# A change to a kernel

A Trainium2 kernel in raw Bass. Each change is traced through the code before it is run; then its result is given, and at the end why.

## The inputs

From the reference program:

~~~python
kernel_name = 'mk_gnn_resnorm_d2_gnn_r32_08b7fe'
_drawn_inputs = setup_inputs
def setup_inputs(seed: int=0):
    np.random.seed(seed)
    _w = jnp.asarray
    def _rec_inputs():
        import jax
        import jax.numpy as jnp
        _gk = jax.random.key(seed)
        x = -0.0002117 + 1 * jax.random.normal(jax.random.fold_in(_gk, 1), (3125, 256), jnp.float32)
        src = jax.random.randint(jax.random.fold_in(_gk, 2), (50000,), 0, 3125, jnp.int32)
        dst = jnp.minimum((3125 * jax.random.uniform(jax.random.fold_in(_gk, 3), (50000,)) ** 2.0).astype(jnp.int32), 99999)
        _o = jnp.argsort(dst, stable=True)
        src = src[_o]
        dst = dst[_o]
        edge_weight = jax.random.uniform(jax.random.fold_in(_gk, 12), (50000,), jnp.float32, 0.0, 1)
        return (x, src, dst, edge_weight)
    x, src, dst, edge_weight = _rec_inputs()
    def _L0_gnn_setup():
        import jax, jax.numpy as jnp
        import numpy as np
        N_NODES = 3125
        N_EDGES = 50000
        IN_FEATS = 256
        OUT_FEATS = 256
        key = jax.random.key(seed)
        k_h, k_norm, k_w, k_b, k_src, k_dst = jax.random.split(key, 6)
        stdv = 1.0 / np.sqrt(OUT_FEATS)
        return {'h': jax.random.normal(k_h, (N_NODES, IN_FEATS), dtype=jnp.float32), 'sym_norm': jax.random.uniform(k_norm, (N_EDGES,), dtype=jnp.float32), 'W': jax.random.uniform(k_w, (IN_FEATS, OUT_FEATS), dtype=jnp.float32, minval=-stdv, maxval=stdv), 'b': jax.random.uniform(k_b, (OUT_FEATS,), dtype=jnp.float32, minval=-stdv, maxval=stdv), 'src': jax.random.randint(k_src, (N_EDGES,), 0, N_NODES, dtype=jnp.int32), 'dst': jax.random.randint(k_dst, (N_EDGES,), 0, N_NODES, dtype=jnp.int32)}
    _L0_gnn_all = _L0_gnn_setup()
    _L0_gnn_in = {k: v for k, v in _L0_gnn_all.items() if k in ('W', 'b')}
    del _L0_gnn_all
    def _L1_gnn_setup():
        import jax, jax.numpy as jnp
        import numpy as np
        N_NODES = 50000
        N_EDGES = 25000
        HIDDEN = 256
        K_HOP = 3
        key = jax.random.key(seed)
        k1, k2, k3, k4 = jax.random.split(key, 4)
        x = jax.random.normal(k1, (N_NODES, HIDDEN), dtype=jnp.float32)
        W = jax.random.normal(k2, (K_HOP, HIDDEN, HIDDEN), dtype=jnp.float32) / jnp.sqrt(HIDDEN).astype(jnp.float32)
        b = jnp.zeros((K_HOP, HIDDEN), dtype=jnp.float32)
        src = jax.random.randint(k3, (N_EDGES,), 0, N_NODES, dtype=jnp.int32)
        dst = jax.random.randint(k4, (N_EDGES,), 0, N_NODES, dtype=jnp.int32)
        return {'x': x, 'W': W, 'b': b, 'src': src, 'dst': dst}
    _L1_gnn_all = _L1_gnn_setup()
    _L1_gnn_in = {k: v for k, v in _L1_gnn_all.items() if k in ('W', 'b')}
    del _L1_gnn_all
    return {'x': x, 'src': src, 'dst': dst, 'edge_weight': edge_weight, 'L0_gnn_W': _L0_gnn_in['W'], 'L0_gnn_b': _L0_gnn_in['b'], 'L1_gnn_W': _L1_gnn_in['W'], 'L1_gnn_b': _L1_gnn_in['b']}
def setup_inputs(seed=0):
    import zlib
    import numpy as np
    out = dict(_drawn_inputs(seed))
    spreads = {'L1_gnn_b': (0.0, 0.1)}
    factors = {'L0_gnn_b': 2.893}
    for name, (base, spread) in spreads.items():
        noise = np.random.default_rng([zlib.crc32(name.encode()), seed]).standard_normal(out[name].shape)
        drawn = base * np.exp(spread * noise) if base else spread * noise
        out[name] = jnp.asarray(drawn.astype(out[name].dtype))
    for name, factor in factors.items():
        out[name] = (out[name] * factor).astype(out[name].dtype)
    return out
~~~

## The kernel

This version passes the check below. Parts that the changes do not touch are left out, as marked.

~~~python
import concourse.bass as bass
from concourse import mybir
from contextlib import ExitStack
F32 = mybir.dt.float32
F16 = mybir.dt.float16
BF16 = mybir.dt.bfloat16
I32 = mybir.dt.int32
ALU = mybir.AluOpType
ACT = mybir.ActivationFunctionType
AX = mybir.AxisListType
P = 128
N, D, E = 3125, 256, 50000
HOPS = 3
NT = -(-N // P)
NLAST = N - (NT - 1) * P
NPAD = NT * P
HALVES = D // P
PARTS = 3
BC = 2
UB = 4
UC = UB * BC
NU = -(-E // (P * UC))
CH = NU * UC
SETS = 2
NPAIRS = NU // 2
assert NU == 2 * NPAIRS + 1
NB = NU * UB
W = 64
WB = 32
WA = 16
ND = 1536
GC = 512
GD = ND // GC
AW = ND + WA
ACCW = NPAD + W
MN = NT * WA
LEAD = 9
DENSE_UNITS = 9
HOP_UNITS = 15
FIRST = NU - HOP_UNITS
EVACS = (4, 7, DENSE_UNITS)
CHOOSE = 3
TAILS = {9: (0, 4), 10: (4, 8), 11: (8, 12), 12: (12, 16), 13: (16, 20), 14: (20, 22)}
REST = 22
DEGREES = {8: (0, 8), 10: (8, 16), 12: (16, 20), 13: (20, 22)}
SCALED = [*DEGREES.values(), (REST, NT)]
PADU = 2
HEAD = 21
PAD_DST = 8000
EXACT = 256.0
def settled(i):
    return max([hi for u, (lo, hi) in [*TAILS.items(), *DEGREES.items()] if u <= i], default=0)
SPREAD = 16
EPS = 1e-5
def gnn_program(nc, x, src_c, dst_c, wt_c, dst_r, w0, b0, w1, b1, out):
    ctx = ExitStack()
    with ctx:
        def sb(name, shape, dt):
            return ctx.enter_context(nc.sbuf_tensor(name, shape, dt))
        def ps(name, shape):
            return ctx.enter_context(nc.psum_tensor(name, shape, F32))
        def sem(name):
            return ctx.enter_context(nc.semaphore(name))
        stat_d = nc.dram_tensor("stat_d", (2, CH), F32).ap()
        x1_d = nc.dram_tensor("x1_d", (NPAD, D), F32).ap()
        hp_d = [nc.dram_tensor(f"hp_d{i}", (NPAD, PARTS * D), BF16).ap() for i in range(2)]
        src = sb("src", [P, CH + PADU * UC], I32)
        dst_i = sb("dst_i", [P, CH], I32)
        dst = sb("dst", [P, CH], F32)
        dloc = sb("dloc", [P, CH], F32)
        dsel_all = sb("dsel_all", [P, CH + PADU * UC], F32)
        dsel = dsel_all[:, 0:CH]
        tmp = sb("tmp", [P, CH], F32)
        edge_mem = sb("edge_mem", [P, 8 * D], F32)
        edge_tab = edge_mem[:, 0:NU * 5 * UC].rearrange("p (u i c) -> p u i c", i=5, c=UC)
        unit_tabs = [sb(f"unit_tab{p}", [P, 5, UC], F32) for p in range(SETS)]
        KEY, SRCR, LOC, WT, SRCT = range(5)
        srow = sb("srow", [NB // BC, 2, BC * BC], F32)
        stat = sb("stat", [P, 2, CH], F32)
        gbase = sb("gbase", [P, NB], F32)
        gtab = sb("gtab", [P, UB + NB + PADU * UB], I32)
        uidx = sb("uidx", [P, NB], F32)
        upto = sb("upto", [P, NB], F32)
        wstep = sb("wstep", [P, NB], F32)
        bt0 = sb("bt0", [P, NB], F32)
        scf = sb("scf", [P, 6], F32)
        scal = sb("scal", [P, 3], I32)
        thr = sb("thr", [P, 2], F32)
        iotm = sb("iotm", [P, MN], F16)
        iotr = sb("iotr", [P, P], BF16)
        iotw = sb("iotw", [P, W], F32)
        zeros = sb("zeros", [P, GC], BF16)
        ones = sb("ones", [P, P], F32)
        zcol = sb("zcol", [P, 1], F32)
        epsc = sb("epsc", [P, 1], F32)
        W0 = sb("W0", [P, HALVES, D], F32)
        W1 = sb("W1", [P, HOPS, HALVES, D], F32)
        ones_h = sb("ones_h", [P, P], BF16)
        b0s = sb("b0s", [1, D], F32)
        b0p = sb("b0p", [1, PARTS, D], BF16)
        b1s = sb("b1s", [P, HOPS, D], F32)
        A = sb("A", [P, NT, AW], BF16)
        hp = sb("hp", [P, NT, PARTS, D], BF16)
        acc = sb("acc", [P, HALVES, ACCW], F32)
        rows = sb("rows", [P, UC, PARTS * D], BF16)
        rows_f = rows[:, :, :].bitcast(F32)
        stage = sb("stage", [P, SETS * UC], I32)
        hot_1 = sb("hot_1", [P, UC, W], BF16)
        hp_flat = hp[:, :, :, :].rearrange("p q k d -> p (q k d)")
        at = [0]
        def in_hp(shape, dt):
            size = 1
            for n in shape[1:]:
                size *= n
            size *= 2 if dt in (F32, I32) else 1
            view = hp_flat[0:shape[0], at[0]:at[0] + size]
            at[0] += size
            return view if dt is BF16 else view.bitcast(dt)
        RD = BC * BC * P
        itmp = in_hp([P, CH], I32)
        wt = in_hp([P, CH], F32)
        drow_i = in_hp([NB // BC, RD], I32)
        drow = in_hp([NB // BC, RD], F32)
        prelude, at[0] = at[0], 0
        hot_m = in_hp([P, UC, MN], BF16).rearrange("p (k m) -> p k m", k=UC)
        hot_r = [in_hp([P, UC, P], BF16).rearrange("p (k m) -> p k m", k=UC) for _ in range(SETS)]
        assert prelude <= at[0]
        hot_q = [in_hp([P, UC, NT], BF16).rearrange("p (k m) -> p k m", k=UC) for _ in range(SETS)]
        hot_w = [in_hp([P, UC, W], F32).rearrange("p (k m) -> p k m", k=UC) for _ in range(SETS)]
        share_a = in_hp([P, UC, MN], BF16).rearrange("p (k m) -> p k m", k=UC)
        srcq = in_hp([P, CH], F32)
        cbase = in_hp([P, CH], F32)
        cloc = in_hp([P, CH], F32)
        atab = in_hp([P, UC + CH], I32)
        bt1 = in_hp([P, NB], F32)
        need = in_hp([P, NB], F32)
        rows_2 = in_hp([P, UC, D], F32).rearrange("p (k d) -> p k d", k=UC)
        def row_slot(p, k):
            return rows_2[:, k, :] if p else rows_f[:, k, 0:D]
        norm = sb("norm", [P, 2, NT], F32)
        ring = sb("ring", [P, ACCW], F32)
        indeg = ring[0:1, :]
        viol = sb("viol", [P, 1], F32)
        xp = ring[:, 0:4 * D].rearrange("p (k d) -> p k d", k=4)
        vv = ring[:, 4 * D:8 * D].rearrange("p (k d) -> p k d", k=4)
        xin = ring[:, 8 * D:12 * D].rearrange("p (k d) -> p k d", k=4)
        res = ring[:, 4 * D:12 * D].rearrange("p (k d) -> p k d", k=8)
        xr = edge_mem[:, 0:4 * D].rearrange("p (k d) -> p k d", k=4)
        xp_mid = edge_mem[:, 0:4 * D].rearrange("p (k d) -> p k d", k=4)
        vv_mid = edge_mem[:, 4 * D:8 * D].rearrange("p (k d) -> p k d", k=4)
        def xp_of(f):
            return xp_mid if 0 < f < HOPS else xp
        def vv_of(f):
            return vv_mid if 0 < f < HOPS else vv
        bst = sb("bst", [P, 4, 6], F32)
        mv = sb("mv", [P, 4, 2], F32)
        sd = sb("sd", [P, 4], F32)
        rs = sb("rs", [P, 4], F32)
        psA = [ps(f"psA{i}", [P, 2 * GC]) for i in range(2)]
        psG = ps("psG", [P, GC])
        psH = ps("psH", [P, GC])
        psW = [ps(f"psW{i}", [P, GC]) for i in range(2)]
        hist = psH[:, 0:NT]
        def share_bank(f, i):
            return psG if i == 0 else psH
        def share(f, b):
            at = (b % 2) * HALVES * W
            bank = share_bank(f, b // 2) if f or b < 2 else psW[b - 2]
            return bank[:, at:at + HALVES * W].rearrange("p (h d) -> p h d", h=HALVES)
        def share_deg(f, b):
            at = 2 * HALVES * W + (b % 2) * W
            return share_bank(f, b // 2)[0:1, at:at + W]
        s_in = sem("s_in")
        s_inr = sem("s_inr")
        s_src = sem("s_src")
        s_wts = sem("s_wts")
        s_need = sem("s_need")
        s_iota = sem("s_iota")
        s_const = sem("s_const")
        s_hist = sem("s_hist")
        s_srow = sem("s_srow")
        s_sd = sem("s_sd")
        s_st = sem("s_st")
        s_scal = sem("s_scal")
        s_dve = sem("s_dve")
        s_tick = sem("s_tick")
        s_viol = sem("s_viol")
        s_vsum = sem("s_vsum")
        s_deg = sem("s_deg")
        s_norm = sem("s_norm")
        s_bld = sem("s_bld")
        s_clear = sem("s_clear")
        s_eq = sem("s_eq")
        s_unit = sem("s_unit")
        s_evac = sem("s_evac")
        s_adda = sem("s_adda")
        s_csum = sem("s_csum")
        s_ind = sem("s_ind")
        s_xr = sem("s_xr")
        s_turn = sem("s_turn")
        s_b0 = sem("s_b0")
        def phase_sems(f):
            first, last, name = f == 0, f == HOPS, f"f{f}"
            def only(use, what):
                return sem(f"{name}_{what}") if use else None
            return {
                "landed": [[sem(f"{name}_landed{p}_{b}") for b in range(UB)] for p in range(SETS)] if first
                else [sem(f"{name}_landed{b}") for b in range(UB)],
                "staged": sem(f"{name}_staged"),
                "hot": sem(f"{name}_hot"),
                "done": sem(f"{name}_done"),
                "added": sem(f"{name}_added"),
                "round": sem(f"{name}_round"),
                "lin": sem(f"{name}_lin"),
                "nrm": sem(f"{name}_nrm"),
                "clear": only(not first, "clear"),
                "degs": only(f == 1, "degs"),
                "dense": only(not first, "dense"),
                "aggr": only(not first, "aggr"),
                "xin": [sem(f"{name}_xin{k}") for k in range(8 if last else 4)] if first or last else None,
                "out": [sem(f"{name}_out{k}") for k in range(4)] if first or last else None,
                "free": only(first or last, "free"),
                "var": only(first or last, "var"),
                "std": only(first or last, "std"),
                "vhi": only(not last, "vhi"),
                "rem": only(not last, "rem"),
                "mid": only(not last, "mid"),
                "low": only(not last, "low"),
                "hpd": only(not last, "hpd"),
            }
        S = [phase_sems(f) for f in range(HOPS + 1)]
        EARLY = {
            "landed": [sem(f"early_landed{b}") for b in range(UB)],
            "staged": sem("early_staged"),
            "hot": sem("early_hot"),
            "done": sem("early_done"),
            "added": sem("early_added"),
            "degs": sem("early_degs"),
        }
        def tile_rows(t):
            return NLAST if t == NT - 1 else P
        def even_parts(t):
            even = tile_rows(t) // SPREAD * SPREAD
            return [r for r in ((0, even), (even, tile_rows(t))) if r[0] < r[1]]
        def rounds_of(eng):
            return eng.value_load(scal[0:1, 0:1], min_val=1, max_val=NPAD // WA + 1)
        def build_pairs_of(eng):
            return eng.value_load(scal[0:1, 1:2], min_val=1, max_val=NPAIRS)
        def extra_rounds_of(eng):
            return eng.value_load(scal[0:1, 2:3], min_val=0, max_val=NPAD // WA + 1)
        def first_block_loops(eng, unit, ahead=None, after_build=None, after=None):
            eng.wait_ge(s_scal, 1)
            rounds = rounds_of(eng)
            nbp = build_pairs_of(eng)
            nbu = 2 * nbp + 1
            def pair(m, j, build):
                for p in (1, 0):
                    u = 2 * m + 2 - p
                    use = j * NPAIRS + m if p else j * (NPAIRS + 1) + m + 1
                    unit(u, p, use, j * NU + u, j * nbu + u if build else None)
            with eng.Fori(0, rounds) as j:
                if ahead:
                    ahead(j)
                unit(0, 0, j * (NPAIRS + 1), j * NU, j * nbu)
                with eng.Fori(0, nbp) as m:
                    pair(m, j, True)
                if after_build:
                    after_build(j * nbu + nbu, nbu)
                with eng.If(nbp < NPAIRS):
                    with eng.Fori(nbp, NPAIRS) as m:
                        pair(m, j, False)
                if after:
                    after(j * NU + NU)
        def free_at(first, q, b):
            return q * UB + UB + b + 1 if first else q * UB + b + 1
        def build_bank(b):
            return psA[b % 2][:, :].rearrange("p (c m) -> p c m", c=BC)[:, :, 0:MN]
        def col_sum(g):
            return (psA[1][0:1, 0:GC], psA[1][0:1, GC:2 * GC], psG[0:1, 0:GC])[g]
        def lin_bank(f, t):
            return psA[1][:, (t % 2) * GC:(t % 2) * GC + D] if f else psW[t % 2][:, 0:D]
        def turned(lo, hi):
            return psA[0][:, lo:hi]
        def psD(g, h):
            return psA[g][:, h * GC:(h + 1) * GC] if g < 2 else psW[h][:, :]
        OPEN0, CLOSE0 = 11, 4
        PER0 = OPEN0 + CLOSE0
        CLEARS = 3
        ADDA = 1 + (UB - 1) * BC
        block = ctx.enter_context(nc.Block())
        @block.sync
        def _(sp):
            sp.dma_start(drow_i[:, :], dst_r).then_inc(s_inr, 16)
            sp.dma_start(src[:, 0:CH], src_c).then_inc(s_src, 16)
            sp.dma_start(dst_i[:, :], dst_c).then_inc(s_in, 16)
            sp.dma_start(wt[:, :], wt_c).then_inc(s_in, 16)
            sp.wait_ge(s_srow, 1)
            sp.dma_start(stat_d.rearrange("k (p j) -> p k j", j=BC * BC), srow[:, :, :]).then_inc(s_sd, 16)
            sp.wait_ge(s_sd, 16)
            sp.dma_start(stat[:, :, :], stat_d.unsqueeze(0).to_broadcast([P, 2, CH])).then_inc(s_st, 16)
            sp.dma_start(W0[:, :, :], w0.rearrange("(h p) n -> p h n", p=P)).then_inc(s_wts, 16)
            sp.dma_start(W1[:, :, :, :], w1.rearrange("k (h p) n -> p k h n", p=P)).then_inc(s_wts, 16)
            sp.dma_start(b0s[:, :], b0.unsqueeze(0)).then_inc(s_wts, 16)
            sp.dma_start(b1s[:, :, :], b1.unsqueeze(0).to_broadcast([P, HOPS, D])).then_inc(s_wts, 16)
            for f in range(HOPS + 1):
                s = S[f]
                last = f == HOPS
                source = x if f == 0 else x1_d
                slots = res if last else xin
                depth = slots.shape[1]
                def load(t):
                    k, n = t % depth, P if last else tile_rows(t)
                    if t >= depth:
                        sp.wait_ge(s["free"], t - depth + 1)
                    if t == NT - 1 and f == 0:
                        sp.wait_ge(s_const, 2)
                    sp.dma_start(slots[0:n, k, :], source[t * P:t * P + n, :]).then_inc(s["xin"][k], 16)
                if f == 0 or last:
                    for t in range(depth - 1):
                        load(t)
                for step in range(NT + 3):
                    t = step
                    if (f == 0 or last) and t < NT:
                        if t + depth - 1 < NT:
                            load(t + depth - 1)
                        if f == 0:
                            sp.wait_ge(s_xr, t + 1)
                            sp.dma_start(x1_d[t * P:(t + 1) * P, :], xr[:, t % 4, :]).then_inc(s["out"][t % 4], 16)
                        else:
                            sp.wait_ge(s["nrm"], t + 1)
                            for lo, hi in even_parts(t):
                                sp.dma_start(out[t * P + lo:t * P + hi, :],
                                             xp[lo:hi, t % 4, :]).then_inc(s["out"][t % 4], 16)
                    t = step - 3
                    if not last and t >= 0:
                        sp.wait_ge(s["low"], t + 1)
                        sp.dma_start(hp_d[f % 2][t * P:(t + 1) * P, :],
                                     hp[:, t, :, :].rearrange("p k d -> p (k d)")).then_inc(s["hpd"], 16)
                if f == 0 or last:
                    for k in range(4):
                        stored = sum(len(even_parts(t)) if last else 1 for t in range(k, NT, 4))
                        sp.wait_ge(s["out"][k], 16 * stored)
                if not last:
                    sp.wait_ge(s["hpd"], 16 * NT)
        @block.gpsimd
        def _(pool):
            pool.iota(iotm[:, :], [[1, MN]], base=0, channel_multiplier=0,
                      allow_small_or_imprecise_dtypes=True).then_inc(s_iota, 1)
            pool.iota(iotr[:, :], [[1, P]], base=0, channel_multiplier=0,
                      allow_small_or_imprecise_dtypes=True).then_inc(s_iota, 1)
            pool.iota(iotw[:, :], [[1, W]], base=0, channel_multiplier=0,
                      allow_small_or_imprecise_dtypes=True).then_inc(s_iota, 1)
            pool.iota(uidx[:, :], [[1, NU], [0, UB]], base=0, channel_multiplier=0,
                      allow_small_or_imprecise_dtypes=True).then_inc(s_iota, 1)
            pool.iota(upto[:, UB:], [[2, NPAIRS], [0, 2 * UB]], base=3, channel_multiplier=0,
                      allow_small_or_imprecise_dtypes=True).then_inc(s_iota, 1)
            def gather_unit(p, q, j):
                for b in range(UB):
                    pool.wait_ge(S[0]["staged"], (q + SETS * j) * UB + b + 1)
                    pool.sem_inc(s_tick, 1)
                    for c in range(BC):
                        k = b * BC + c
                        at = p * UC + k
                        pool.indirect_dma_start(row_slot(p, k), None, x,
                                                bass.IndirectOffsetOnAxis(ap=stage[:, at:at + 1], axis=0)
                                                ).then_inc(S[0]["landed"][p][b], 16)
            for p in range(SETS):
                gather_unit(p, p, 0)
            pool.wait_ge(s_wts, 64)
            rest = vv[0:1, 0, :]
            nc.gpsimd.tensor_copy(b0p[:, 0, :], b0s[:, :]).then_inc(s_b0, 1)
            pool.wait_ge(s_b0, 1)
            nc.gpsimd.tensor_tensor(rest, b0s[:, :], b0p[:, 0, :], ALU.subtract).then_inc(s_b0, 1)
            pool.wait_ge(s_b0, 2)
            nc.gpsimd.tensor_copy(b0p[:, 1, :], rest).then_inc(s_b0, 1)
            pool.wait_ge(s_b0, 3)
            nc.gpsimd.tensor_tensor(b0p[:, 2, :], rest, b0p[:, 1, :], ALU.subtract).then_inc(s_b0, 1)
            steps = [0, *range(FIRST, NU + 1)]
            for lo, hi in zip(steps, steps[1:]):
                pool.memset(need[:, lo * UB:hi * UB], float(settled(lo - FIRST) * P)).then_inc(s_need, 1)
            pool.wait_ge(s_scal, 1)
            with pool.Fori(0, rounds_of(pool)) as j:
                with pool.If(j > 0):
                    for p in range(SETS):
                        gather_unit(p, j * NU + p, j)
                gather_unit(0, j * NU + 2, j)
                with pool.Fori(1, NPAIRS) as m:
                    gather_unit(1, j * NU + 2 * m + 1, j)
                    gather_unit(0, j * NU + 2 * m + 2, j)
            for t in range(NT):
                pool.wait_ge(S[0]["nrm"], t + 1)
                if t >= 4:
                    pool.wait_ge(S[0]["out"][t % 4], 16 * (t // 4))
                if t >= 2:
                    pool.wait_ge(S[0]["low"], t - 1)
                nc.gpsimd.tensor_tensor(xr[:, t % 4, :], xp[:, t % 4, :], b1s[:, HOPS - 1, :],
                                        ALU.add).then_inc(s_xr, 1)
                done = t * P
# ... lines 399 to 408 left out
                def hop_gather(r, k, column):
                    pool.indirect_dma_start(rows[:, k, :], None, hp_d[(f - 1) % 2],
                                            bass.IndirectOffsetOnAxis(ap=column, axis=0)
                                            ).then_inc(r["landed"][k // BC], 16)
# ... lines 413 to 434 left out
        def _(act):
# ... lines 436 to 438 left out
            nc.scalar.copy(acc[:, :, :].rearrange("p h n -> p (h n)"),
                           zcol[:, 0:1].to_broadcast([P, HALVES * ACCW])).then_inc(S[0]["added"], 1)
            def evacuate(b, n):
                act.wait_ge(s_bld, n + 1 + UB)
                act.wait_ge(s_adda, n * BC + 1)
                slot = b * BC
                nc.scalar.copy(share_a[:, slot:slot + BC, :], build_bank(b)).then_inc(s_evac, 1)
            def stage_block(u, p, b):
                at = p * UC + b * BC
                nc.scalar.copy(stage[:, at:at + BC],
                               src[:, bass.ds(u * UC + b * BC, BC)]).then_inc(S[0]["staged"], 1)
            def first_unit(u, p, use, q, qb):
                for b in range(UB):
                    if qb is not None:
                        evacuate(b, qb * UB + b)
                    act.wait_ge(S[0]["done"], (q + SETS) * UB + b + 1)
                    stage_block(u + SETS, p, b)
            def clear():
                for bank in (psG, *psW):
                    nc.scalar.copy(bank[:, :], zcol[:, 0:1].to_broadcast([P, GC])).then_inc(s_clear, 1)
            def open_round(j):
                with act.If(j > 0):
# ... lines 461 to 480 left out
            def tail(f, steps):
# ... lines 482 to 484 left out
                for t in steps:
# ... lines 486 to 490 left out
                    if not last and 0 <= a < NT:
                        act.wait_ge(s["nrm"], a + 1)
                        if a >= 4:
                            act.wait_ge(s["low"], a - 3)
# ... lines 495 to 506 left out
            for f in range(1, HOPS + 1):
                s = S[f]
                def stage_early(i, b):
                    nc.scalar.copy(stage[:, b * BC:(b + 1) * BC],
                                   src[:, bass.ds(i * UC + b * BC, BC)]).then_inc(EARLY["staged"], 1)
# ... lines 512 to 523 left out
                for t in range(NT + 2):
                    for g, (lo, hi) in enumerate(SCALED):
                        if f == 1 and lo == t:
                            act.wait_ge(s_deg, g + 2)
                            nc.scalar.activation(norm[:, 1, lo:hi], norm[:, 1, lo:hi], ACT.Sqrt).then_inc(s_norm, 1)
                    tail(f, [t])
        @block.vector
        def _(dve):
            chain = [0]
            def start(ins):
                chain[0] += 1
                ins.then_inc(s_dve, 1)
                return chain[0]
            def link(ins):
                dve.wait_ge(s_dve, start(ins))
# ... lines 539 to 542 left out
            def v(name, *args, **kw):
                link(ops[name](*args, **kw))
            def by_unit(tab):
                return tab[:, :].rearrange("p (u c) -> p u c", c=UC)
            def column(i):
                return edge_tab[:, :, i, :]
            def per_chunk(tab):
                return tab[:, :].unsqueeze(2).to_broadcast([P, NB, BC])
            def per_block(tab):
                return tab[:, :].rearrange("p (b c) -> p b c", c=BC)
# ... lines 553 to 566 left out
            rows_v = drow[:, :].rearrange("p (j e) -> p j e", j=BC * BC)
            v("red", srow[:, 0, :], rows_v, axis=AX.X, op=ALU.min)
            even = itmp[0:NB // BC, 0:BC * BC]
            v("cp", even, srow[:, 0, :])
# ... lines 571 to 585 left out
            dve.wait_ge(s_iota, 5)
            v("red", gbase[:, :], per_block(stat[:, 0, :]), axis=AX.X, op=ALU.min)
            v("cp", cbase[:, :], stat[:, 0, :])
            v("stt", bt1[:, :], gbase[:, :], float(ND), upto[:, :], ALU.is_lt, ALU.mult)
# ... lines 590 to 610 left out
            def open_block(j):
                with dve.If(j > 0):
                    run_chain(S[0]["round"], j * PER0, close_first)
                run_chain(S[0]["round"], j * PER0 + CLOSE0, open_first)
                dve.wait_ge(s_clear, j * CLEARS + CLEARS)
                dve.sem_inc(s_tick, 1)
            def run_chain(chained, done, steps):
                for i, make in enumerate(steps):
                    make().then_inc(chained, 1)
                    dve.wait_ge(chained, done + i + 1)
                dve.sem_inc(s_tick, 1)
            vec = nc.vector
            open_first = [
# ... lines 624 to 626 left out
                lambda: vec.tensor_tensor(cloc[:, :], dst[:, :], cbase[:, :], ALU.subtract),
                lambda: vec.tensor_scalar(atab[:, UC:], cbase[:, :], float(ND), None, ALU.min),
                lambda: vec.scalar_tensor_tensor(column(KEY), by_unit(srcq), float(WA), by_unit(cloc),
                                                 ALU.mult, ALU.add),
# ... lines 631 to 636 left out
            close_first = [
                lambda: vec.tensor_tensor(gbase[:, :], gbase[:, :], wstep[:, :], ALU.add),
                lambda: vec.tensor_scalar(gbase[:, :], gbase[:, :], float(NPAD), None, ALU.min),
                lambda: vec.tensor_scalar(cbase[:, :], cbase[:, :], float(WA), float(NPAD), ALU.add, ALU.min),
                lambda: vec.memset(column(SRCT), -1.0),
            ]
            assert (len(open_first), len(close_first)) == (OPEN0, CLOSE0)
            def starts(tab, at, n, most):
                _, regs = nc.values_load_multi_w_load_instructions(
                    tab[0:1, bass.ds(at, n)], engines=[mybir.EngineType.DVE], min_val=0, max_val=most,
                    skip_runtime_bounds_check_because="the starts are clamped to it")
                return regs
            def add_gather(b, gst, q, width):
                dve.wait_ge(S[0]["done"], q * UB + SETS * UB + (1 if b < 2 else b) + 1)
                dve.wait_ge(S[0]["added"], q * UB + b + 1)
                win = acc[:, :, bass.ds(gst[b], width)]
                vec.tensor_tensor(win, win, share(0, b)[:, :, 0:width], ALU.add).then_inc(S[0]["added"], 1)
            def add_build(b, c, ast, n):
                if c == 0:
                    dve.wait_ge(s_evac, n + 3)
                dve.wait_ge(s_adda, n * BC + c + ADDA)
                win = A[:, :, bass.ds(ast[b * BC + c], WA)]
                vec.tensor_tensor(win, win, share_a[:, b * BC + c, :].rearrange("p (q d) -> p q d", d=WA),
                                  ALU.add).then_inc(s_adda, 1)
            def first_unit(u, p, use, q, qb):
                s = S[0]
                first = isinstance(u, int)
                width = W if qb is None else WB
                unit_tab = unit_tabs[p]
# ... lines 666 to 672 left out
                def gather_add(b):
                    if adds:
                        add_gather(b, gst, q - 1, width)
                def build_add(b, c):
                    if builds:
                        add_build(b, c, ast, (qb - 1) * UB + b)
# ... lines 679 to 684 left out
                    def spread(i, n):
                        return unit_tab[:, i, c0:c0 + BC].unsqueeze(2).to_broadcast([P, BC, n])
# ... lines 687 to 715 left out
            def close_build(qb, nbu):
                ast = starts(atab, nbu * UC, UC, ND)
                for b in range(UB):
                    for c in range(BC):
                        add_build(b, c, ast, (qb - 1) * UB + b)
            def first_close(q):
                gst = starts(gtab, NU * UB, UB, NPAD)
                for b in range(UB):
                    add_gather(b, gst, q - 1, W)
# ... lines 725 to 734 left out
            v("stt", bt1[:, :], bt1[:, :], float(ND), bt0[:, :], ALU.is_ge, ALU.mult)
            v("red", scf[:, 2:3], bt1[:, :], axis=AX.X, op=ALU.min)
            v("ts", scf[:, 2:3], scf[:, 2:3], float(NU - 1), float(FIRST), ALU.add, ALU.is_ge)
            def choose_path():
                dve.wait_ge(s_vsum, 1)
                v("ts", thr[:, 1:2], psH[:, P:P + 1], 0.0, None, ALU.is_equal)
                v("ts", thr[:, 0:1], thr[:, 1:2], float(ND), None, ALU.mult)
                v("tt", scf[:, 2:3], scf[:, 2:3], thr[:, 1:2], ALU.mult)
                v("stt", scf[:, 2:3], scf[:, 0:1], 1.0, scf[:, 2:3], ALU.is_equal, ALU.mult)
                v("tt", scf[:, 2:3], scf[:, 2:3], scf[:, 3:4], ALU.mult)
                v("ts", scf[:, 2:3], scf[:, 2:3], -1.0, 1.0, ALU.mult, ALU.add)
                v("tt", scf[:, 2:3], scf[:, 2:3], scf[:, 0:1], ALU.mult)
                vec.tensor_copy(scal[:, 2:3], scf[:, 2:3]).then_inc(s_scal, 1)
            def tail(f, steps):
# ... lines 749 to 752 left out
                for step in steps:
                    t = step
                    if t < NT:
# ... lines 756 to 763 left out
                        if f == 0:
                            dve.wait_ge(s["xin"][k], 16 * (t // 4 + 1))
                            vec.scalar_tensor_tensor(xp[:, k, :], psW[t % 2][:, 0:D], 0.0, xin[:, k, :],
                                                     ALU.max, ALU.add).then_inc(s["free"], 1)
                        elif last:
# ... lines 769 to 771 left out
                        else:
                            vec.scalar_tensor_tensor(xp[:, k, :], lin_bank(f, t), norm[:, 1, t:t + 1],
                                                     b1s[:, f - 1, :], ALU.mult, ALU.add).then_inc(s["nrm"], 1)
                    k, kb = t % 4, (t - 1) % 4
                    before = normed and 1 <= t < NT + 1
# ... lines 777 to 782 left out
                    if before:
                        dve.wait_ge(s_dve, inverse)
                        vec.tensor_scalar(xp[:, kb, :], xp[:, kb, :], mv[:, kb, 0:1], rs[:, kb:kb + 1],
                                          ALU.subtract, ALU.mult).then_inc(s["nrm"], 1)
                    if normed and t < NT:
                        dve.wait_ge(s_dve, stats)
# ... lines 789 to 802 left out
            dve.wait_ge(s_need, HOP_UNITS + 1)
            v("red", bt1[:, :], per_block(stat[:, 0, :]), axis=AX.X, op=ALU.min)
            v("tt", bt1[:, :], bt1[:, :], need[:, :], ALU.subtract)
            v("red", scf[:, 3:4], bt1[:, :], axis=AX.X, op=ALU.min)
            v("ts", scf[:, 3:4], scf[:, 3:4], 0.0, None, ALU.is_ge)
            tail(0, range(1, CHOOSE))
# ... lines 809 to 818 left out
            reset_gather = [
                lambda: vec.tensor_reduce(gbase[:, :], per_block(stat[:, 0, :]), axis=AX.X, op=ALU.min)]
            next_gather = [
                lambda: vec.tensor_scalar(gbase[:, :], gbase[:, :], float(W), float(NPAD), ALU.add, ALU.min)]
            park = [lambda: vec.memset(gbase[:, :], float(NPAD))]
            PERH = len(select) + len(next_gather)
# ... lines 825 to 831 left out
            dve.wait_ge(s_csum, 1)
            for g in range(GD):
                last = vec.tensor_scalar(indeg[:, g * GC:(g + 1) * GC], col_sum(g), thr[0:1, 1:2], None, ALU.mult)
            last.then_inc(s_ind, 1)
            dve.wait_ge(s_ind, 1)
            for f in range(1, HOPS + 1):
                s = S[f]
                def hots(r, u, pair):
                    at = u * UC + pair * BC
                    n = 2 * BC
                    vec.tensor_tensor(hot_1[:, pair * BC:pair * BC + n, :],
                                      iotr[:, 0:W].unsqueeze(1).to_broadcast([P, n, W]),
                                      dsel_all[:, bass.ds(at, n)].unsqueeze(2).to_broadcast([P, n, W]),
                                      ALU.is_equal).then_inc(r["hot"], 1)
# ... lines 846 to 860 left out
                def hots_first(r, u):
                    for pair in (0, 2):
                        hots(r, u, pair)
                def scale(g):
                    lo, hi = SCALED[g]
                    dve.wait_ge(s_turn, g + 1)
                    v("ts", norm[:, 1, lo:hi], turned(lo, hi), 1.0, None, ALU.max)
                    vec.reciprocal(norm[:, 1, lo:hi], norm[:, 1, lo:hi]).then_inc(s_deg, 1)
                def tail_steps(steps):
                    for t in steps:
                        for g, (lo, hi) in enumerate(SCALED):
                            if f == 1 and lo == t:
                                dve.wait_ge(s_norm, g + 2)
                        tail(f, [t])
                def open_adds(r):
                    dve.sem_inc(r["added"], UB)
                    if f == 1:
                        dve.sem_inc(r["degs"], UB)
                def dense_out(g, to):
                    dve.wait_ge(s["added"], to * UB + UB)
                    dve.wait_ge(s["dense"], g + 1)
                    for h in range(HALVES):
                        win = acc[:, h, g * GC:(g + 1) * GC]
                        vec.scalar_tensor_tensor(win, psD(g, h), thr[:, 1:2], win, ALU.mult,
                                                 ALU.add).then_inc(s["aggr"], 1)
                    dve.wait_ge(s["aggr"], (g + 1) * HALVES)
                dve.wait_ge(s["clear"], NT if f == 1 else 2)
                with dve.If(extra > 0):
# ... lines 889 to 904 left out
                for i in range(HOP_UNITS):
                    def between(pair):
                        lo, hi = TAILS.get(i, (0, 0))
                        tail_steps(t for t in (lo + pair, lo + pair + 1) if t < hi)
                        if f == 1 and pair and i in DEGREES:
                            scale(SCALED.index(DEGREES[i]))
                    hop_unit(s, FIRST + i, i, between)
                    if i + 1 in EVACS:
                        dense_out(EVACS.index(i + 1), i + 1)
                if f == 1:
                    scale(len(SCALED) - 1)
                tail_steps(range(REST, NT + 3))
        @block.tensor
        def _(pe):
# ... lines 919 to 923 left out
            def first_round(j):
                pe.wait_ge(s_clear, j * CLEARS + CLEARS)
                pe.wait_ge(S[0]["added"], j * NU * UB + 1)
            def first_unit(u, p, use, q, qb):
                s = S[0]
                first = isinstance(u, int)
                for b in range(UB):
                    slots = range(b * BC, (b + 1) * BC)
# ... lines 932 to 934 left out
                    if qb is not None:
                        pe.wait_ge(s_evac, qb * UB + b + 1)
                        for k in slots:
                            last = mm(psA[b % 2][:, (k - slots[0]) * GC:(k - slots[0]) * GC + MN], hot_r[p][:, k, :],
                                      hot_m[:, k, :], start=True, stop=True)
                        last.then_inc(s_bld, 1)
                    pe.wait_ge(s["landed"][p][b], (use * 16 + 16) * BC)
                    if not first and b != 1:
                        pe.wait_ge(s["added"], q * UB - 2 + max(b, 1))
                    width = W if qb is None else WB
                    for h in range(HALVES):
                        for k in slots:
                            last = mm(share(0, b)[:, h, 0:width], row_slot(p, k)[:, h * P:(h + 1) * P],
                                      hot_w[p][:, k, 0:width], start=k == slots[0], stop=k == slots[-1])
                    last.then_inc(s["done"], 1)
            first_block_loops(pe, first_unit, ahead=first_round)
            mm(psH[:, :], zeros[:, 0:P], zeros[:, :], start=False, stop=True).then_inc(s_hist, 1)
            pe.wait_ge(s_wts, 64)
            pe.wait_ge(s_b0, 4)
            pe.wait_ge(s_scal, 1)
            rounds, build_pairs = rounds_of(pe), build_pairs_of(pe)
            pe.wait_ge(S[0]["added"], rounds * (NU * UB) + 1)
            def lin(f, t, last_step):
                s = S[f]
                if t >= 2:
                    pe.wait_ge(s["free"] if f in (0, HOPS) else s["nrm"], t - 1)
                for h in range(HALVES):
                    lhs = acc[:, h, t * P:(t + 1) * P]
                    rhs = W1[:, f - 1, h, :] if f else W0[:, h, :]
                    last = mm(lin_bank(f, t), lhs, rhs, start=h == 0, stop=last_step and h == HALVES - 1)
                return last
            def first_tail():
                s = S[0]
                for t in range(NT):
                    lin(0, t, False)
                    for part in range(PARTS):
                        last = mm(psW[t % 2][:, 0:D], ones_h[0:1, 0:P], b0p[:, part, :], start=False,
                                  stop=part == PARTS - 1)
                    last.then_inc(s["lin"], 1)
                    if t == 0:
                        pe.wait_ge(s_viol, 1)
                        mm(psH[:, P:P + 1], ones[:, :], viol[:, :], start=True, stop=True).then_inc(s_vsum, 1)
                    for g in range(GD):
                        last = mm(col_sum(g), ones_h[:, 0:1], A[:, t, g * GC:(g + 1) * GC],
                                  start=t == 0, stop=t == NT - 1)
                    if t == NT - 1:
                        last.then_inc(s_csum, 1)
            pe.wait_ge(s_adda, rounds * (build_pairs * (2 * UC) + UC) + ADDA)
            first_tail()
            pe.wait_ge(s_scal, 2)
            extra = extra_rounds_of(pe)
            for f in range(1, HOPS + 1):
                s = S[f]
                prev = S[f - 1]
                def gather_block(r, q, e, b, landed):
                    slots = range(b * BC, (b + 1) * BC)
                    pe.wait_ge(r["landed"][b], landed)
                    if b % 2 == 0:
                        pe.wait_ge(r["hot"], e * 2 + b // 2 + 1)
                        pe.wait_ge(r["added"], q * UB + b + 2)
                        if f == 1:
                            pe.wait_ge(r["degs"], q * UB + b + 2)
                    if f == 1:
                        for k in slots:
                            mm(share_deg(f, b), ones_h[:, 0:1], hot_1[:, k, :],
                               start=k == slots[0], stop=k == slots[-1])
                    for h in range(HALVES):
                        for k in slots:
                            for part in range(PARTS):
                                at = part * D + h * P
                                last = mm(share(f, b)[:, h, :], rows[:, k, at:at + P], hot_1[:, k, :],
                                          start=k == slots[0] and part == 0,
                                          stop=k == slots[-1] and part == PARTS - 1)
                    last.then_inc(r["done"], 1)
                def gather_unit(r, q, e):
                    landed = pe.snap((q * 16 + 16) * BC)
                    for b in range(UB):
                        gather_block(r, q, e, b, landed)
                def dense_tile(n):
                    g, t = divmod(n, NT)
                    if g == 0:
                        pe.wait_ge(prev["low"], t + 1)
                    if n == NT and f == 1:
                        pe.wait_ge(s_ind, 1)
                    if n == NT and f > 1:
                        pe.wait_ge(prev["nrm"], NT)
                    if n == (GD - 1) * NT and f == 1:
                        pe.wait_ge(prev["free"], NT)
                    for part in range(PARTS):
                        for h in range(HALVES):
                            last = mm(psD(g, h), hp[:, t, part, h * P:(h + 1) * P], A[:, t, g * GC:(g + 1) * GC],
                                      start=t == 0 and part == 0, stop=t == NT - 1 and part == PARTS - 1)
                    if t == NT - 1:
                        last.then_inc(s["dense"], 1)
                with pe.If(extra > 0):
                    if f == 1:
                        pe.sem_inc(EARLY["done"], UB)
                    with pe.Fori(0, extra) as j:
                        with pe.Fori(0, NU) as i:
                            q = extra * ((f - 1) * NU) + j * NU + i
                            gather_unit(EARLY, q, q + extra * (f - 1) + j)
                    pe.wait_ge(EARLY["done"], extra * (f * NU * UB) + UB)
                    pe.sem_inc(s_tick, 1)
                pe.sem_inc(s["done"], UB)
                for n in range(LEAD):
                    dense_tile(n)
                at = LEAD
                def turn(g):
                    lo, hi = SCALED[g]
                    for t in range(lo, hi):
                        last = mm(turned(t, t + 1), indeg[:, t * P:(t + 1) * P], ones[0:1, 0:1], start=True, stop=True)
                    last.then_inc(s_turn, 1)
                for i in range(HOP_UNITS):
                    for b in range(UB):
                        gather_block(s, i, i, b, (i * 16 + 16) * BC)
                        to = min(LEAD + (i * UB + b + 1) * (GD * NT - LEAD) // (DENSE_UNITS * UB), GD * NT)
                        for n in range(at, to):
                            dense_tile(n)
                        at = to
                        if i in TAILS and b == 0:
                            pe.wait_ge(s["aggr"], GD * HALVES)
                            pe.wait_ge(s["added"], i * UB + UB)
                        lo, hi = TAILS.get(i, (0, 0))
                        if lo + b < hi:
                            lin(f, lo + b, True).then_inc(s["lin"], 1)
                    if f == 1 and i in DEGREES:
                        if i < DENSE_UNITS:
                            pe.wait_ge(s["aggr"], HALVES)
                        pe.wait_ge(s["degs"], i * UB + UB)
                        turn(SCALED.index(DEGREES[i]))
                pe.wait_ge(s["added"], HOP_UNITS * UB + UB)
                if f == 1:
                    pe.wait_ge(s["degs"], HOP_UNITS * UB + UB)
                    turn(len(SCALED) - 1)
                for t in range(REST, NT):
                    lin(f, t, True).then_inc(s["lin"], 1)
def kernel(x, src, dst, edge_weight, L0_gnn_W, L0_gnn_b, L1_gnn_W, L1_gnn_b):
    import numpy as np
    import concourse.bacc as bacc
    from concourse.bass_utils import run_bass_kernel_spmd
    def padded(a, fill):
        return np.concatenate([np.asarray(a), np.full(CH * P - E, fill, np.asarray(a).dtype)])
    def columns(a):
        return np.ascontiguousarray(a.reshape(CH, P).T)
    dst_p = padded(dst, PAD_DST)
    arrays = {
        "x": np.ascontiguousarray(x),
        "src_c": columns(padded(src, 0)),
        "dst_c": columns(dst_p),
        "wt_c": columns(padded(edge_weight, 0)),
        "dst_r": np.ascontiguousarray(dst_p.reshape(NB // BC, BC * BC * P)),
        "w0": np.ascontiguousarray(L0_gnn_W),
        "b0": np.ascontiguousarray(L0_gnn_b),
        "w1": np.ascontiguousarray(L1_gnn_W),
        "b1": np.ascontiguousarray(L1_gnn_b),
    }
    nc = bacc.Bacc("TRN2", target_bir_lowering=False, num_devices=1)
    ins = [nc.dram_tensor(k + "_in", a.shape, mybir.dt.from_np(a.dtype), kind="ExternalInput").ap()
           for k, a in arrays.items()]
    out = nc.dram_tensor("out_0", (N, D), F32, kind="ExternalOutput").ap()
    gnn_program(nc, *ins, out)
    r = run_bass_kernel_spmd(nc, [{k + "_in": a for k, a in arrays.items()}], core_ids=[0])
    return r.results[0]["out_0"]
~~~

## The check

Each version is built for the chip and then run in the instruction-level simulator with its race detector on. The run must end, and the outputs must be finite and agree with the reference within bounds. A version can fail by a data race, a semaphore race, a deadlock, NaN or inf, wrong values, a read of memory that it has not written, or a refusal by the build. The simulator fills memory that was never written with NaN and refuses most reads of bytes that still belong to an earlier tile.

## Change 1, to the kernel above

~~~diff
--- before.py
+++ after.py
@@ -35,14 +35,16 @@
 ACCW = NPAD + W
 MN = NT * WA
 LEAD = 9
-DENSE_UNITS = 9
+DENSE_UNITS = 11
 HOP_UNITS = 15
 FIRST = NU - HOP_UNITS
-EVACS = (4, 7, DENSE_UNITS)
+EVACS = (4, 8, DENSE_UNITS)
 CHOOSE = 3
-TAILS = {9: (0, 4), 10: (4, 8), 11: (8, 12), 12: (12, 16), 13: (16, 20), 14: (20, 22)}
+TAILS = {5: (0, 1), 6: (1, 2), 7: (2, 3), 8: (3, 4), 9: (4, 6), 10: (6, 8),
+         11: (8, 12), 12: (12, 16), 13: (16, 20), 14: (20, 22)}
+EARLY_TILES = 8
 REST = 22
-DEGREES = {8: (0, 8), 10: (8, 16), 12: (16, 20), 13: (20, 22)}
+DEGREES = {6: (0, 8), 10: (8, 16), 12: (16, 20), 13: (20, 22)}
 SCALED = [*DEGREES.values(), (REST, NT)]
 PADU = 2
 HEAD = 21
@@ -278,9 +280,9 @@
         def col_sum(g):
             return (psA[1][0:1, 0:GC], psA[1][0:1, GC:2 * GC], psG[0:1, 0:GC])[g]
         def lin_bank(f, t):
-            return psA[1][:, (t % 2) * GC:(t % 2) * GC + D] if f else psW[t % 2][:, 0:D]
+            return psA[int(t >= EARLY_TILES)][:, (t % 2) * GC:(t % 2) * GC + D] if f else psW[t % 2][:, 0:D]
         def turned(lo, hi):
-            return psA[0][:, lo:hi]
+            return psA[0][:, GC + lo:GC + hi]
         def psD(g, h):
             return psA[g][:, h * GC:(h + 1) * GC] if g < 2 else psW[h][:, :]
         OPEN0, CLOSE0 = 11, 4
@@ -1051,15 +1053,17 @@
                         for n in range(at, to):
                             dense_tile(n)
                         at = to
+                        lo, hi = TAILS.get(i, (0, 0))
                         if i in TAILS and b == 0:
-                            pe.wait_ge(s["aggr"], GD * HALVES)
+                            pe.wait_ge(s["aggr"], (min((hi - 1) * P // GC, GD - 1) + 1) * HALVES)
                             pe.wait_ge(s["added"], i * UB + UB)
-                        lo, hi = TAILS.get(i, (0, 0))
                         if lo + b < hi:
                             lin(f, lo + b, True).then_inc(s["lin"], 1)
                     if f == 1 and i in DEGREES:
-                        if i < DENSE_UNITS:
+                        if i < DENSE_UNITS - 1:
                             pe.wait_ge(s["aggr"], HALVES)
+                        else:
+                            pe.wait_ge(s["nrm"], EARLY_TILES)
                         pe.wait_ge(s["degs"], i * UB + UB)
                         turn(SCALED.index(DEGREES[i]))
                 pe.wait_ge(s["added"], HOP_UNITS * UB + UB)
~~~

### Trace

1. The diff, hunk by hunk.
- Constants: `DENSE_UNITS` 9 to 11 and `EVACS` to (4, 8, 11). `TAILS` gains units 5 to 8 with one tile each, and units 9 and 10 get two tiles each. `EARLY_TILES = 8` is new. The first `DEGREES` key moves from 8 to 6. These drive the `aggr`, `dense`, `lin`, `s_turn`, `s_deg` and `s_norm` traffic, and `need` through `settled`.
- `lin_bank`: for f >= 1, tiles 0 to 7 move to `psA[0]`; later tiles stay in `psA[1]`.
- `turned`: moves from column lo to column GC + lo of `psA[0]`, its second bank.
- PE loop: the `aggr` threshold now depends on hi. The turn guard becomes `i < DENSE_UNITS - 1`, otherwise `nrm >= EARLY_TILES`.

2. Dense pacing. NT = 25, GD = 3, so there are 75 tiles, 9 of them in the lead. With k = 4i + b + 1, `to` = min(9 + 66k//44, 75).
- Group 0 is issued when `to` >= 25: k = 11 gives 25, so unit 2, b = 2.
- Group 1 needs 50: k = 28 gives 51, so unit 6, b = 3.
- Group 2 needs 75: k = 44, so unit 10, b = 3.
- `dense_out` runs on DVE after units 3, 7 and 10, waiting for `dense` 1, 2 and 3. Each group is issued by then. The pacing closes.

3. Is the `aggr` threshold enough for each tile? Tile t lies in group t // 4.
- Units 5 to 8, hi = 1 to 4: (hi-1)*128//512 = 0, threshold 2. Group 0 reaches 2 after DVE unit 3.
- Units 9 and 10, hi = 6 and 8: 640//512 = 1 and 896//512 = 1, threshold 4, reached after unit 7.
- Unit 11, hi = 12: 1408//512 = 2, threshold 6, reached after unit 10.

Each lin therefore reads `acc` with its dense part added, and no threshold lies ahead of its `dense_out`.

4. Can later gather units still touch early tiles? `settled` is derived from the new tables: `settled(5)` = 1 and `settled(6)` = 8. `need` for those units becomes 128 and 1024. `steps` still has 17 entries, so there are 16 memsets and `s_need >= HOP_UNITS + 1` is met. For these inputs, unit 34 starts at edge 34816, where dst is near 3125 * 0.696^2, about 1515, above both limits. If the data failed the test, `scf[:, 3:4]` would become 0 and steer to the extra rounds. Closed by the derived table.

5. Does `lin_bank` meet live data in `psA[0]`? `psD(0, h)` holds group 0 in both its banks until `dense_out(0)` has read them. The first tail waits for `aggr >= 2`, which both of those reads raise. `psA[1]`, still accumulating group 1 in unit 5, is not touched by tiles 0 to 7. The first use of `psA[1]` by lin is tile 8 in unit 11, behind `aggr >= 6`. This part holds.

6. Turned columns. `turn(0)` in unit 6 writes `psA[0][:, 512:520]`. `lin(f, 1)` is also issued in unit 6, at b = 0, and `lin_bank(f, 1)` is `psA[0][:, 512:768]`. Is tile 1 read before turn writes? For i = 6 the guard is `i < 10`, so only `aggr >= 2` and `degs >= 28` are waited for. No printed PE wait between them names `nrm`, so tile 1's columns 0 to 7 can be overwritten. That is a suspect overlap. Whether it is ever reached depends on the order in DVE, which is next.

7. DVE order for f = 1. For unit i, `between(pair)` runs `tail_steps` and afterwards `scale(SCALED.index(DEGREES[i]))` when pair is nonzero and i is in `DEGREES`. Inside `tail_steps`:
`if f == 1 and lo == t: dve.wait_ge(s_norm, g + 2)`.
For t = 0, `SCALED[0]` = (0, 8), so the wait is `s_norm >= 2`, before `tail(f, [0])`.

Earlier version: tile 0 came in unit 9 and `scale(0)` in unit 8. The other groups of `DEGREES`: tile 8 in unit 11 after scale in 10, tile 16 in 13 after 12, tile 20 in 14 after 13.

New version: tile 0 comes in unit 5, with `TAILS[5]` = (0, 1), and `scale(0)` in unit 6. The other three groups of `DEGREES` keep their order.

8. Can `s_norm` reach 2 without `scale(0)`? ACT raises it with the Sqrt on `norm[:, 1, 0:8]`, after `act.wait_ge(s_deg, g + 2)`, that is `s_deg >= 2`. `s_deg` is raised by the `vec.reciprocal` in `scale(g)`, on DVE. Could other increments, in lines left out, already bring the counts to 2? Then in the passing version ACT's Sqrt would not be ordered behind `scale(0)`'s reciprocal, nor DVE's use of `norm[:, 1, 0:1]` behind that Sqrt. The offset of 2 fits one earlier increment on each semaphore, and group 0 supplies the second. So `s_norm >= 2` does need `scale(0)`.

9. The resulting cycle. DVE at unit 5 waits for `s_norm >= 2`. ACT waits for `s_deg >= 2`. That increment is an instruction of DVE's own stream in unit 6, behind the blocked wait. The Trainium skill's "PSUM — Partial Sum Buffer" states that the VectorE queue is strict FIFO, and the wait itself stands in DVE's instruction stream, so unit 6 cannot be reached. The interior of `hop_unit` is left out, but `between` is made and passed in iteration i = 5 and tile 0 belongs to no other iteration, so the order of units is fixed whatever `hop_unit` does inside.

10. Could another engine release it or fail earlier? PE's `lin(1, 0, True)` in unit 5 can complete, but it raises only `lin`. `turn(0)` is preceded in unit 6 by `added >= 6*4 + 4 = 28` and `degs >= 28`, and DVE supplies those counts through its unit work. With DVE stopped inside unit 5, the overlap of step 6 is not shown to be reached. Before the stop, step 5 found the new banks ordered.

11. Weighing. The wait of step 7 holds on every schedule in f = 1, whether or not extra rounds run, since the 15 hop units follow either way. The `turned` overlap lies behind it. The forecast is that DVE, ACT and then PE stop for ever in the first hop.

Verdict before the run: it deadlocks (chance of passing: 3 in 100).

### Result

The version deadlocked.

~~~text
DeadlockException: Deadlock detected!
simulate(): machine quiescent with 52 timeline(s) still parked — deadlock:
  core 0 I-10281: parked on SemWait { wait: SyncWait { sync_type: semaphore, id: 167, ant_name: Some("f1_added"), wait_mode: sem_ge_imm, wait_value: Some(28), wait_reg: None }, receive_overhead_ns: 29 }
  core 0 I-122
~~~

## Trying a fix

Steps 7 to 9 found it: tile 0 in unit 5 precedes `scale(0)` in unit 6. The message, cut after its second entry, parks on `f1_added` 28, unit 6's threshold in step 10. Early tails must start in unit 7, which also closes step 6's overlap and protects `hp`.

~~~diff
--- before.py
+++ after.py
@@ -41,5 +41,5 @@
 EVACS = (4, 8, DENSE_UNITS)
 CHOOSE = 3
-TAILS = {5: (0, 1), 6: (1, 2), 7: (2, 3), 8: (3, 4), 9: (4, 6), 10: (6, 8),
+TAILS = {7: (0, 2), 8: (2, 4), 9: (4, 6), 10: (6, 8),
          11: (8, 12), 12: (12, 16), 13: (16, 20), 14: (20, 22)}
 EARLY_TILES = 8
~~~

`scale(0)` in unit 6 now precedes tile 0, and unit 7's `added >= 32` puts `lin(1, 1)` behind its read. Dense reads of `hp` tiles 0 and 1, n = 50 and 51, are issued by unit 7, b = 0, before their lins; tiles 2 to 7 also follow theirs. Starting the tails at unit 5 would likely overwrite `hp` too early. Thresholds 2, 4 and 6 stay reachable. The left-out tail waits are the remaining risk. Chance of passing: 88 in 100.

The patched version failed with a data race.

~~~text
PsumBankConflict: PSUM bank conflict (core 0): PE WRITE(psA0) and the earlier DVE READ(psA0) both use PSUM bank 1, partitions 0-31, and nothing orders them: the earlier instruction is DVE instruction #2128 and engine PE is only synchronized with DVE instructions through #2125. Two engines may not access one 2048-byte PSUM bank within the same 32-partition quadrant at the same time, reads included and whether or not their bytes overlap (here partitions 0-127 on DVE and 0-127 on PE): the bank is one single-ported RAM per partition and the hardware does not arbitrate. On trn2 the NEFF runs to completion and NRT reports TRAINIUM_NC_ERROR_TYPE_PSUM_COLLISION (NRT_EXEC_COMPLETED_WITH_ERR, code 1004), a colliding read can return corrupted data and a colliding Activation or DVE write is mostly dropped; measured for every pairing of a PE write, an Activation read or write and a DVE read or write in one block, clean across quadrants and across banks. Order the two with a semaphore wait, or put them on different banks. (neuron-cc's scheduler fences such pairs, in a pass concourse does not run; 
~~~

### A second try, on top of the first

The first fault is gone, and a collision that it hid now shows. The message, cut at its end, names a PE write and a DVE read, #2128, in `psA0`, bank 1, with PE synchronized only through #2125. With the moved `turned`, `scale(0)` reads columns 512 to 519 in unit 6, and `lin(1, 1)` writes columns 512 to 767 in unit 7 behind `added >= 32`. The first forecast took that count to follow the read; DVE likely makes unit 6's adds before `between(2)`, so the count can precede `scale(0)`. PE has to wait for that read itself. The `reciprocal` in `scale(0)` follows its linked `ts` and raises `s_deg`, to 2 by ACT's `g + 2`. `turn(1)` already waits for `nrm >= 8`.

~~~diff
--- before.py
+++ after.py
@@ -1057,4 +1057,6 @@
                         if i in TAILS and b == 0:
                             pe.wait_ge(s["aggr"], (min((hi - 1) * P // GC, GD - 1) + 1) * HALVES)
+                            if f == 1:
+                                pe.wait_ge(s_deg, 2)
                             pe.wait_ge(s["added"], i * UB + UB)
                         if lo + b < hi:
~~~

`s_deg >= 2` puts every lin of the first hop after `scale(0)`'s read. No cycle arises: PE issues `turn(0)` in unit 6, before this wait, and `dense_out`'s counts show that DVE's unit 6 needs only gathers up to unit 6. Later increments of `s_deg` follow the one counted, so repeated waits are safe. The count of 2 rests on ACT's printed wait; a left-out ordering in the tails could still fail. Chance of passing: 86 in 100.

The patched version passed the check.

The run bears out both edits; the version was not run on a chip. It cures both faults and gives up tails in units 5 and 6; tile 0's lin, in the other bank, also waits now. "must start in unit 7" is too narrow: any unit after 6 follows `scale(0)`. That `added >= 32` puts `lin(1, 1)` behind the read was false: the first run collided. Nor had the first fault hidden that collision: in change 1 `lin(1, 1)` stood before `turn(0)`, and the first patch moved it behind. `dense_out`'s counts show which adds DVE has issued by the end of a unit, not that it issues none ahead; the passing run shows that no cycle arises. Both tries guessed at `hop_unit`'s left-out order; the guard on `hp` was not tested alone.

## Why change 1 failed

A wait may not precede, in one instruction stream, the work that it depends on through another engine. The rule comes from the code: before the change `scale(0)` stood in unit 8 and tile 0 in unit 9. By the Trainium skill VectorE's queue is strict FIFO, so a chip would hang too (not run).

The second fault has another rule. By the Trainium skill's "PSUM — Partial Sum Buffer", two engines that use one bank and one 32-partition quadrant at the same time collide, reads included, so a semaphore has to order them. A count of finished adds orders PE only behind what DVE did before those adds. Before the change nothing more was needed here: `turned` lay in `psA[0]` and `lin_bank` for f >= 1 in `psA[1]`.

The trace in hindsight. The forecast was right. Steps 7 to 9 decided it, and they hold: the `s_norm >= 2` wait in unit 5 against `scale(0)` in unit 6.

Step 8 infers the earlier increments of `s_deg` and `s_norm` from the offset of 2, because their lines are left out. The stop agrees with that, and with step 10's count.

Step 6 rightly suspected the shared bank, but looked only at `turn(0)` overwriting tile 1. That order was not reached. With tile 1 moved behind `turn(0)`, the opposite one showed: tile 1's write against `scale(0)`'s read. The patched version orders it by `s_deg >= 2`.

The trace passed over `hp`. Group 2 reads tile 0 at n = 50, in unit 6 at b = 3, while the tail of tile 0 began in unit 5. Its writes to `hp` are left out, so an early overwrite is likely, not shown. In the patched version PE issues those reads before the lin of the same tile.

To carry over. When a table moves tiles to earlier loop trips, check for each group that the trip which produces its scale still precedes, in the same engine's stream, the trip that waits for it through another engine. Where tiles move to another PSUM bank, check that a semaphore orders each access there, directly or through later work, against the accesses of other engines to the same bank and quadrant.
